# Two-stage split between directly scattered and staged late edge rows in the final pass

A Trainium2 kernel in raw Bass, reviewed for correctness before it was run.

## The reference

~~~python
import numpy as np
import jax
import jax.numpy as jnp
def _softmax(x, axis=-1):
    return jax.nn.softmax(x, axis=axis)
def _gelu(x):
    return jax.nn.gelu(x, approximate=True)
def _silu(x):
    return jax.nn.silu(x)
def _sigmoid(x):
    return jax.nn.sigmoid(x)
def _layernorm(x, axis=-1, eps=1e-05):
    m = jnp.mean(x, axis=axis, keepdims=True)
    v = jnp.var(x, axis=axis, keepdims=True)
    return (x - m) / jnp.sqrt(v + eps)
def _scatter_add(tgt, idx, src, axis=0):
    return tgt.at[idx].add(src)
def _segment_sum(src, seg, n):
    return jax.ops.segment_sum(src, seg, n)
kernel_name = 'mk_gnn_resnorm_d2_gnn_r64_06a3cc'
def setup_inputs(seed: int=0):
    np.random.seed(seed)
    _w = jnp.asarray
    def _rec_inputs():
        import jax
        import jax.numpy as jnp
        _gk = jax.random.key(seed)
        x = -0.0008691 + 1 * jax.random.normal(jax.random.fold_in(_gk, 1), (100000, 128), jnp.float32)
        src = jax.random.randint(jax.random.fold_in(_gk, 2), (25000,), 0, 100000, jnp.int32)
        dst = jnp.minimum((100000 * jax.random.uniform(jax.random.fold_in(_gk, 3), (25000,)) ** 2.0).astype(jnp.int32), 99999)
        _o = jnp.argsort(dst, stable=True)
        src = src[_o]
        dst = dst[_o]
        return (x, src, dst)
    x, src, dst = _rec_inputs()
    def _L0_gnn_setup():
        import jax, jax.numpy as jnp
        import numpy as np
        N_ATOMS = 10000
        N_EDGES = 10000
        IN_F = 128
        OUT_F = 128
        key = jax.random.key(seed)
        k1, k2, k3, k4, k5, k6 = jax.random.split(key, 6)
        atom_features = jax.random.normal(k1, (N_ATOMS, IN_F), dtype=jnp.float32)
        edge_indices = jax.random.randint(k2, (2, N_EDGES), 0, N_ATOMS, dtype=jnp.int64)
        bm_lim = 1.0 / np.sqrt(IN_F * 2)
        bu_lim = 1.0 / np.sqrt(IN_F + OUT_F)
        W_msg = jax.random.uniform(k3, (IN_F * 2, OUT_F), jnp.float32, -bm_lim, bm_lim)
        b_msg = jax.random.uniform(k4, (OUT_F,), jnp.float32, -bm_lim, bm_lim)
        W_upd = jax.random.uniform(k5, (IN_F + OUT_F, OUT_F), jnp.float32, -bu_lim, bu_lim)
        b_upd = jax.random.uniform(k6, (OUT_F,), jnp.float32, -bu_lim, bu_lim)
        return {'atom_features': atom_features, 'edge_indices': edge_indices, 'W_msg': W_msg, 'b_msg': b_msg, 'W_upd': W_upd, 'b_upd': b_upd}
    _L0_gnn_all = _L0_gnn_setup()
    _L0_gnn_in = {k: v for k, v in _L0_gnn_all.items() if k in ('W_msg', 'b_msg', 'W_upd', 'b_upd')}
    del _L0_gnn_all
    def _L1_gnn_setup():
        import jax, jax.numpy as jnp
        import numpy as np
        N = 50000
        E = 25000
        IN = 128
        OUT = 128
        H = 4
        HD = OUT // H
        key = jax.random.key(seed)
        k1, k2, k3, k4, k5 = jax.random.split(key, 5)
        x = jax.random.normal(k1, (N, IN), dtype=jnp.float32)
        edge_index = jax.random.randint(k2, (2, E), 0, N, dtype=jnp.int64)
        W = jax.random.normal(k3, (OUT, IN), dtype=jnp.float32) * (1.0 / np.sqrt(IN))
        att_src = jax.random.normal(k4, (1, H, HD), dtype=jnp.float32) * 0.1
        att_dst = jax.random.normal(k5, (1, H, HD), dtype=jnp.float32) * 0.1
        return {'x': x, 'edge_index': edge_index, 'W': W, 'att_src': att_src, 'att_dst': att_dst}
    _L1_gnn_all = _L1_gnn_setup()
    _L1_gnn_in = {k: v for k, v in _L1_gnn_all.items() if k in ('W', 'att_src', 'att_dst')}
    del _L1_gnn_all
    return {'x': x, 'src': src, 'dst': dst, 'L0_gnn_W_msg': _L0_gnn_in['W_msg'], 'L0_gnn_b_msg': _L0_gnn_in['b_msg'], 'L0_gnn_W_upd': _L0_gnn_in['W_upd'], 'L0_gnn_b_upd': _L0_gnn_in['b_upd'], 'L1_gnn_W': _L1_gnn_in['W'], 'L1_gnn_att_src': _L1_gnn_in['att_src'], 'L1_gnn_att_dst': _L1_gnn_in['att_dst']}
def reference(x, src, dst, L0_gnn_W_msg, L0_gnn_b_msg, L0_gnn_W_upd, L0_gnn_b_upd, L1_gnn_W, L1_gnn_att_src, L1_gnn_att_dst):
    import jax
    import jax.numpy as jnp
    def _L0_gnn_ref(atom_features, edge_indices, W_msg, b_msg, W_upd, b_upd):
        import jax, jax.numpy as jnp
        import numpy as np
        N_ATOMS = 10000
        N_EDGES = 10000
        IN_F = 128
        OUT_F = 128
        src, dst = (edge_indices[0], edge_indices[1])
        edge_in = jnp.concatenate([atom_features[src], atom_features[dst]], axis=-1)
        messages = edge_in @ W_msg + b_msg
        agg = jax.ops.segment_sum(messages, dst, num_segments=atom_features.shape[0])
        upd_in = jnp.concatenate([atom_features, agg], axis=-1)
        return upd_in @ W_upd + b_upd
    def _L1_gnn_ref(x, edge_index, W, att_src, att_dst):
        import jax, jax.numpy as jnp
        import numpy as np
        N = 50000
        E = 25000
        IN = 128
        OUT = 128
        H = 4
        HD = OUT // H
        n = x.shape[0]
        loops = jnp.arange(n, dtype=edge_index.dtype)
        ei = jnp.concatenate([edge_index, jnp.stack([loops, loops])], axis=1)
        src, dst = (ei[0], ei[1])
        h = (x @ W.T).reshape(n, H, HD)
        a_src = jnp.sum(h * att_src, axis=-1)
        a_dst = jnp.sum(h * att_dst, axis=-1)
        alpha = a_src[src] + a_dst[dst]
        alpha = jax.nn.leaky_relu(alpha, negative_slope=0.2)
        m = jax.ops.segment_max(alpha, dst, num_segments=n)
        e = jnp.exp(alpha - m[dst])
        s = jax.ops.segment_sum(e, dst, num_segments=n)
        e = e / s[dst]
        msg = h[src] * (e[:, :, None] + 1.0)
        out = jax.ops.segment_sum(msg, dst, num_segments=n)
        return out.reshape(n, -1)
    edge_index = jnp.stack([src, dst])
    x = _layernorm(x + _L0_gnn_ref(x, edge_index, L0_gnn_W_msg, L0_gnn_b_msg, L0_gnn_W_upd, L0_gnn_b_upd), axis=-1)
    x = _layernorm(x + _L1_gnn_ref(x, edge_index, L1_gnn_W, L1_gnn_att_src, L1_gnn_att_dst), axis=-1)
    return x
_drawn_inputs = setup_inputs
def setup_inputs(seed=0):
    import zlib
    import numpy as np
    out = dict(_drawn_inputs(seed))
    spreads = {}
    factors = {'L0_gnn_b_msg': 8.0, 'L1_gnn_att_dst': 4.43}
    for name, (base, spread) in spreads.items():
        noise = np.random.default_rng([zlib.crc32(name.encode()), seed]).standard_normal(out[name].shape)
        drawn = base * np.exp(spread * noise) if base else spread * noise
        out[name] = jnp.asarray(drawn.astype(out[name].dtype))
    for name, factor in factors.items():
        out[name] = (out[name] * factor).astype(out[name].dtype)
    return out
~~~

## The kernel before

This version passed the check below.

Parts that the change does not touch are left out, as marked.

~~~python
from contextlib import ExitStack
import numpy as np
import concourse.bass as bass
from concourse import mybir
F32, BF16, F16, I32 = mybir.dt.float32, mybir.dt.bfloat16, mybir.dt.float16, mybir.dt.int32
ALU = mybir.AluOpType
ACT = mybir.ActivationFunctionType
AX = mybir.AxisListType
P = 128
EPS = 1e-5
ROOT_EPS = EPS ** 0.5
SLOPE = 0.2
BIG = 1e30
TINY = 1e-30
ROUND = 1.5 * 2.0 ** 30
NO_ROW = 1e6
LATE, LATE_COLS = 18, 196
SOFT_BACK1 = 2
SOFT_MAX = 10
SOFT_BACK2 = 15
SOFT_EXP = 18
SOFT_EXP2 = 20
SOFT_SUM = 21
SOFT_BACK3 = 27
SOFT_W = 30
def build(nc, x, src, dst, w_msg, b_msg, w_upd, b_upd, w_att, att_src, att_dst, out, y_rows, src_rows, node_rows, h_rows, src_cols,
          late_rows, late_idx):
    N, D = x.shape
    E = src.shape[0]
    H, HD = att_src.shape[1], att_src.shape[2]
    T = -(-E // P)
    ST = 4
    NV = T // ST
    J = 4
    GROUP = P * J
    FULL = N // GROUP
    TAIL = (N - FULL * GROUP) // J
    NG = FULL + 1
    C_MORE = range(2, NV, 5)
    B_LESS = range(3, NV - 4, 5)
    B0 = NV
    C0 = B0 + NV - len(B_LESS)
    D0 = C0 + NV + len(C_MORE)
    D_DENSE = NG - D0
    assert D_DENSE < NV
    assert D == P and T == NV * ST and N == FULL * GROUP + TAIL * J and NG == 4 * NV
    assert T * P - E < T and NV % 4 == 1
    NU = T // 2
    A_LOOK, A_NU = 8, 40
    EARLY = P - LATE
    LP = 126
    LT = LATE * LATE_COLS // LP
    LS = -(-LT // 4)
    assert LT * LP == LATE * LATE_COLS and LATE_COLS == T and LS <= 8
    EDGES_LAST = E - (P - 1) * T
    HA, HB = D + H, D + 2 * H
    SENT = N
    x_main = x[0:FULL * GROUP, :].rearrange("(n p j) d -> n p (j d)", p=P, j=J)
    x_tail = x[FULL * GROUP:N, :].rearrange("(p j) d -> p (j d)", j=J)
    out_main = out[0:FULL * GROUP, :].rearrange("(n p j) d -> n p (j d)", p=P, j=J)
    out_tail = out[FULL * GROUP:N, :].rearrange("(p j) d -> p (j d)", j=J)
    with ExitStack() as ctx:
        def sb(name, shape, dt=F32):
            return ctx.enter_context(nc.sbuf_tensor(name, shape, dt))
        def sem(name):
            return ctx.enter_context(nc.semaphore(name))
        def sems(name, n):
            return [sem(f"{name}{k}") for k in range(n)]
        bank = ctx.enter_context(nc.psum_tensor("bank", [P, 8, 512], F32))
        rows = sb("rows", [P, T, D])
        src_i = sb("src_i", [P, T], I32)
        q_i = sb("q_i", [P, T], I32)
        place, counted, code, miss = sb("place", [P, 16]), sb("counted", [P, 16]), sb("code", [P, 8]), sb("miss", [P, 8])
        late_i, groups_due = sb("late_i", [P, LT], I32), sb("groups_due", [P, 1], I32)
        due = sb("due", [P, 1], I32)
        due_f = sb("due_f", [P, 1])
        next_first = sb("next_first", [P, 1], I32)
        same = sb("same", [P, T])
        is_last = sb("is_last", [P, T])
        not_last = sb("not_last", [P, T])
        in_first = sb("in_first", [P, T])
        in_tail = sb("in_tail", [P, T])
        dst_inner = sb("dst_inner", [P, T], I32)
        first_end = sb("first_end", [P, T])
        first_at = sb("first_at", [P, 1], I32)
        first_write = sb("first_write", [P, 1], I32)
        first_base = sb("first_base", [P, 1], I32)
        first_n = sb("first_n", [P, 2])
        first_w = sb("first_w", [P, H])
# ... lines 90 to 100 left out
        edge_w, self_w = [buf.rearrange("p h t -> p (h t)").rearrange("p (t h) -> p t h", h=H) for buf in (hE, hD)]
        dst_i, dst_read, dst_write, iota_i = [hE[:, k, :].bitcast(I32) for k in range(4)]
        key_h, key_hi, key_lo, ones_t = [hD[:, k, :] for k in range(4)]
        src_t = hC.rearrange("p h t -> p (h t)")[:, 0:2 * P]
# ... lines 105 to 158 left out
        head_mask, means = misc[:, 16:16 + H], misc[:, 32:36]
        part = y_e[:, 0, :]
        bias_f = part[:, 0:3 * D]
        rest = x1_t[:, :]
        bias_rest = rest[:, 0:3 * D]
# ... lines 164 to 172 left out
        setup_dve, setup_pe, weights_ready = sem("setup_dve"), sem("setup_pe"), sem("weights_ready")
        x_loaded, out_stored = sems("x_loaded", 4), sems("out_stored", 4)
        xt_made, xt_ready, yz_made = sem("xt_made"), sem("xt_ready"), sem("yz_made")
        stats_done, q_made, s_made, out_ready = sem("stats_done"), sem("q_made"), sem("s_made"), sem("out_ready")
# ... lines 177 to 186 left out
        h_kept, h_stored = sem("h_kept"), sem("h_stored")
        late_idx_saved, late_idx_loaded = sem("late_idx_saved"), sem("late_idx_loaded")
        late_saved, late_loaded, late_scattered = sem("late_saved"), sem("late_loaded"), sem("late_scattered")
        due_made, h_loaded, first_h_landed, tail_carried = (sem("due_made"), sems("h_loaded", 4), sem("first_h_landed"),
                                                            sem("tail_carried"))
# ... lines 192 to 207 left out
        XT_BANK, YZ_BANK = 0, 2
# ... lines 209 to 243 left out
        W_FROM, W_STEPS = 2, 16
        w_near = bank[:, 1, :].rearrange("p (k c) -> p k c", k=2)
        def w_cols(k, v):
            if v < W_FROM:
                return (edge_w, self_w)[k][:, v * ST:(v + 1) * ST, :].rearrange("p j (h u) -> p (j h) u", u=1)
            a = (v - W_FROM) % W_STEPS * ST * H
            return w_near[:, k, a:a + ST * H].rearrange("p (g u) -> p g u", u=1)
        def is_end(v):
            return isinstance(v, int) and v == NV - 1
        def before(g):
            n, u, k = g
            return (n - 1, u - 1, 3) if k == 0 else (n - 1, u, k - 1)
        def parts_of(g):
            return TAIL if isinstance(g[0], int) and g[0] == NG - 1 else P
        def prior(g):
            return None if g[0] == 0 else before(g)
        def fills(v):
            return v // 2 + 1
        def src_buf(u):
            k = u % 4
            return src_b2[:, k, :] if k < 2 else y_e[:, 1, (k - 2) * 2 * P:(k - 1) * 2 * P]
        def h_buf(v):
            return (node if v % 4 < 2 else e_t)[:, v % 2, :]
        def late_buf(k):
            return x_in[:, k, :] if k < 4 else out_st[:, k - 4, :]
        def step_cols(table, v):
            return table[:, bass.ds(v * ST * D, ST * D)]
        LAST_C = group(D0 - 1)
        block = ctx.enter_context(nc.Block())
        @block.sync
        def _(sp):
            sp.dma_start(w_top, w_msg[0:D, :]).then_inc(w_loaded, 16)
            sp.dma_start(w_bot, w_msg[D:2 * D, :]).then_inc(w_loaded, 16)
            sp.dma_start(u_x, w_upd[0:D, :]).then_inc(w_loaded, 16)
            sp.dma_start(u_a, w_upd[D:2 * D, :]).then_inc(w_loaded, 16)
            sp.dma_start(w_nat, w_att[:, :]).then_inc(w_loaded, 16)
            sp.dma_start(b_rows, b_upd.rearrange("(a d) -> a d", a=1).to_broadcast([P, D])).then_inc(w_loaded, 16)
            sp.dma_start(bm_row, b_msg.rearrange("(a d) -> a d", a=1).to_broadcast([P, D])).then_inc(w_loaded, 16)
            with nc.allow_non_contiguous_dma(reason="attention vectors as columns, 512 B each"):
                sp.dma_start(att_col[:, 0:1], att_src.rearrange("o h (c u) -> (o h c) u", u=1)).then_inc(att_loaded, 16)
                sp.dma_start(att_col[:, 1:2], att_dst.rearrange("o h (c u) -> (o h c) u", u=1)).then_inc(att_loaded, 16)
            sp.wait_ge(pool_const, 1)
            for a, b in ((0, 112), (112, P - 1)):
                sp.dma_start(src_i[a:b, :], src[a * T:b * T].rearrange("(p t) -> p t", t=T)).then_inc(src_loaded, 16)
                sp.dma_start(dst_i[a:b, :], dst[a * T:b * T].rearrange("(p t) -> p t", t=T)).then_inc(dst_loaded, 16)
            tail_edges = slice((P - 1) * T, E)
            sp.dma_start(src_i[P - 1:P, 0:EDGES_LAST], src[tail_edges].rearrange("(p t) -> p t", p=1)).then_inc(src_loaded, 16)
            sp.dma_start(dst_i[P - 1:P, 0:EDGES_LAST], dst[tail_edges].rearrange("(p t) -> p t", p=1)).then_inc(dst_loaded, 16)
            with nc.allow_non_contiguous_dma(reason="the first destination of each partition"):
                sp.dma_start(next_first[0:P - 1, :], dst[T:P * T - T + 1 + 0:T].rearrange("(p t) -> p t", t=1)
                             ).then_inc(dst_loaded, 16)
            def load_x(g):
                n, u, k = g
                if not isinstance(n, int) or n >= 4:
                    sp.wait_ge(xt_made, n - 3)
                if isinstance(n, int) and n == NG - 1:
                    sp.dma_start(x_in[0:TAIL, k, :], x_tail).then_inc(x_loaded[k], 16)
                elif isinstance(n, int):
                    sp.dma_start(x_in[:, k, :], x_main[n]).then_inc(x_loaded[k], 16)
                else:
                    sp.dma_start(x_in[:, k, :], x_main[bass.ds(n, 1)].rearrange("a p f -> (a p) f")
                                 ).then_inc(x_loaded[k], 16)
            def store_out(g):
                n, u, k = g
                sp.wait_ge(out_ready, 2 * n + 2)
                if isinstance(n, int) and n == NG - 1:
                    sp.dma_start(out_tail, out_st[0:TAIL, k, :]).then_inc(out_stored[k], 16)
                elif isinstance(n, int):
                    sp.dma_start(out_main[n], out_st[:, k, :]).then_inc(out_stored[k], 16)
                else:
                    sp.dma_start(out_main[bass.ds(n, 1)].rearrange("a p f -> (a p) f"), out_st[:, k, :]
                                 ).then_inc(out_stored[k], 16)
            def ahead(g, by=3):
                n, u, k = g
                if isinstance(n, int) and n + by >= NG:
                    return None
                return (n + by, u + (k + by) // 4, (k + by) % 4)
            def dense(g):
                if ahead(g) is not None:
                    load_x(ahead(g))
                if prior(g) is not None:
                    store_out(prior(g))
            def load_src(u):
                atleast(sp, ge_made, u - 3)
                if u == 0:
                    sp.wait_ge(src_cols_saved, 32)
                sp.dma_start(src_buf(u), src_cols[2 * u:2 * u + 2, :].rearrange("(a t) p -> a (t p)", a=1
                                                                                ).to_broadcast([P, 2 * P])
                             ).then_inc(src_b_landed[u % 4], 16)
            def step_a(v, i, s, g, first):
                if v == 4:
                    sp.wait_ge(look_ready, 1)
                    sp.dma_start(src_cols[0:P, :], src_t[:, 0:P]).then_inc(src_cols_saved, 16)
                    sp.dma_start(src_cols[P:T, :], src_t[0:T - P, P:2 * P]).then_inc(src_cols_saved, 16)
                    sp.dma_start(late_idx[:, :], dst_inner[EARLY:P, 0:LATE_COLS]).then_inc(late_idx_saved, 16)
                dense(g)
                if 0 <= v - A_LOOK + 3 < A_NU:
                    load_src(v - A_LOOK + 3)
                sp.wait_ge(ysrc_made, v + 1)
                sp.dma_start(step_cols(src_rows, v), y_src[:, s % 2, :]).then_inc(src_saved[s % 2], 16)
            for k in range(3):
                load_x((k, 0, k))
            over_steps(0, step_a)
            sp.wait_ge(late_idx_saved, 16)
            sp.dma_start(late_i[0:LP, :], late_idx.rearrange("q t -> (q t)").rearrange("(p i) -> p i", i=LT)
                         ).then_inc(late_idx_loaded, 16)
            def store_node(v, i, s):
                sp.wait_ge(x1_made, v + 1)
                sp.dma_start(node_rows[:, bass.ds(v * ST * D, ST * D)], node[:, s % 2, :]).then_inc(node_stored[s % 2], 16)
            def store_y(v, s):
                sp.wait_ge(y_made, v + 1)
                sp.dma_start(y_rows[:, bass.ds(v * ST * D, ST * D)], y_e[:, s % 2, :]).then_inc(y_stored[s % 2], 16)
            def store_h(v):
                sp.wait_ge(h_kept, v + 1)
                sp.dma_start(step_cols(h_rows, v), h_st).then_inc(h_stored, 16)
            def step_b(v, i, s, gs, first):
                for g in gs:
                    dense(g)
                if v >= 2:
                    store_h(v - 2)
                if not first:
                    store_y(v - 1, (s + 1) % 2)
                    store_node(v - 1, None, (s + 1) % 2)
            over_b_steps(step_b)
            store_h(NV - 2)
            store_y(NV - 1, 0)
            store_node(NV - 1, None, 0)
            def load_ys(v):
                atleast(sp, c3_made, v - 3)
                atleast(sp, sq2_done, v - 3)
                sp.dma_start(ring[:, v % 4, :], src_rows[:, bass.ds(v * ST * D, ST * D)]).then_inc(ys_loaded[v % 4], 16)
            sp.wait_ge(src_saved[0], 16 * (NV // 2 + 1))
            sp.wait_ge(src_saved[1], 16 * (NV // 2))
# ... lines 377 to 382 left out
            for v in range(3):
                for u in searches(v):
                    load_src(u)
            def step_c(v, i, s, gs, first):
                for u in searches(v + 3):
                    load_src(u)
                if v > 0 and v + 3 < NV:
                    load_ys(v + 3)
                for g in gs:
                    dense(g)
            over_c_steps(step_c)
            sp.wait_ge(node_stored[0], 16 * (NV // 2 + 1))
            sp.wait_ge(node_stored[1], 16 * (NV // 2))
            sp.wait_ge(h_stored, 16 * NV)
            sp.wait_ge(c3_made, NV)
            sp.wait_ge(sq2_done, NV)
            sp.wait_ge(c4_made, NV)
            def load_d(v):
                atleast(sp, total_made, v - 3)
                sp.dma_start(ring[:, v % 4, :], step_cols(node_rows, v)).then_inc(node_loaded[v % 4], 16)
                atleast(sp, parts_made, v - 3)
                sp.dma_start(h_buf(v), step_cols(h_rows, v)).then_inc(h_loaded[v % 4], 16)
            def store_sums(v):
                sp.wait_ge(summed, v * ST + ST)
                sp.dma_start(step_cols(src_rows, v), rows[:, v * ST:(v + 1) * ST, :].rearrange("p a d -> p (a d)")
                             ).then_inc(sums_stored[v % 4], 16)
            def store_late(v):
                sp.wait_ge(fin_made, v + 1)
                sp.dma_start(step_cols(late_rows, v), rows[EARLY:P, v * ST:(v + 1) * ST, :].rearrange("p a d -> p (a d)")
                             ).then_inc(late_saved, 16)
            for v in range(3):
                load_d(v)
            store_out(LAST_C)
            def step_d(v, i, s, g, done):
                if v > 0:
                    store_sums(v - 1)
                if g is not None and ahead(g) is not None:
                    load_x(ahead(g))
                if v + 3 < NV:
                    load_d(v + 3)
                if v >= 4:
                    store_late(v - 4)
                if done is not None:
                    store_out(done)
            late_tiles = late_rows.rearrange("q (t d) -> (q t) d", d=D).rearrange("(p i) d -> p (i d)", i=LT)
            def load_late():
                sp.wait_ge(late_saved, 16 * NV)
                for k in range(4):
                    sp.wait_ge(out_stored[k], 16 * (NG // 4))
                for k in range(LS):
                    w = min(4, LT - 4 * k) * D
                    sp.dma_start(late_buf(k)[0:LP, 0:w], late_tiles[:, 4 * k * D:4 * k * D + w]).then_inc(late_loaded, 16)
            over_d_steps(step_d)
            store_sums(NV - 1)
            for v in range(NV - 4, NV):
                store_late(v)
            load_late()
        @block.gpsimd
        def _(pool):
            pool.memset(src_i[:, :], 0)
            pool.memset(dst_i, SENT)
            pool.memset(next_first[:, :], 2 * SENT)
            pool.iota(first_base[:, :], pattern=[[0, 1]], base=-1, channel_multiplier=T).then_inc(pool_const, 1)
            pool.memset(ones_f[:, :], 1.0)
            pool.memset(ones_b[:, :], 1.0)
            pool.memset(ones_t, 1.0)
# ... lines 449 to 462 left out
            pool.wait_ge(src_loaded, 48)
            last_node, last_edge = pool.to_reg(N - 1), pool.to_reg(P * T - 1)
            def gather(table, idx, t, dest, landed):
                pool.indirect_dma_start(dest, None, table, bass.IndirectOffsetOnAxis(ap=idx[:, t:t + 1], axis=0)
                                        ).then_inc(landed, 16)
            def tile_of(buf, k, j):
# ... lines 469 to 486 left out
            for v in range(NV):
                gather_dst(v)
            pool.wait_ge(y_stored[0], 16 * (NV // 2 + 1))
            pool.wait_ge(y_stored[1], 16 * (NV // 2))
            for v in range(NV):
                k = v % 4
                pool.wait_ge(q_made_rows, v // 2 + 1)
                pool.wait_ge(ys_loaded[k], 16 * (v // 4 + 1))
                for j in range(ST):
                    t = v * ST + j
                    pool.indirect_dma_start(tile_of(ring, k, j), None, y_rows.rearrange("p (t d) -> (p t) d", d=D),
                                            bass.IndirectOffsetOnAxis(ap=q_i[:, t:t + 1], axis=0),
                                            bounds_check=last_edge, oob_is_err=False).then_inc(ds_landed[k], 16)
            pool.wait_ge(node_stored[0], 16 * (NV // 2 + 1))
            pool.wait_ge(node_stored[1], 16 * (NV // 2))
            pool.wait_ge(h_stored, 16 * NV)
            pool.wait_ge(ge_made, NU)
            for dest, table, landed in ((first_x1, node_rows, first_x1_landed), (first_h, h_rows, first_h_landed)):
                pool.indirect_dma_start(dest, None, table.rearrange("p (t d) -> (p t) d", d=D),
                                        bass.IndirectOffsetOnAxis(ap=first_at[:, :], axis=0)).then_inc(landed, 16)
            pool.wait_ge(due_made, 1)
            stores_due = pool.value_load(groups_due[EARLY - 1:EARLY, 0:1], min_val=16, max_val=16 * (NG // 4))
            for k in range(4):
                pool.wait_ge(out_stored[k], stores_due)
            pool.tensor_tensor(due_f[:, :], ident[:, 0:1], ident[:, 0:1], ALU.subtract)
            for v in range(NV):
                if v == NV - 1:
                    for k in range(4):
                        pool.wait_ge(sums_stored[k], 16 * ((NV - 1 - k) // 4 + 1))
                    pool.indirect_dma_start(first_sum, None, src_rows.rearrange("p (t d) -> (p t) d", d=D),
                                            bass.IndirectOffsetOnAxis(ap=first_at[:, :], axis=0)
                                            ).then_inc(first_sum_landed, 16)
                pool.wait_ge(fin_made, v + 1)
                for j in range(ST):
                    t = v * ST + j
                    pool.indirect_dma_start(out[:, :], bass.IndirectOffsetOnAxis(ap=dst_inner[0:EARLY, t:t + 1], axis=0),
                                            rows[0:EARLY, t, :], None, bounds_check=last_node, oob_is_err=False
                                            ).then_inc(out_scattered, 16)
            pool.wait_ge(late_idx_loaded, 16)
            for k in range(LS):
                pool.wait_ge(late_loaded, 16 * LS)
                for i in range(4 * k, min(4 * k + 4, LT)):
                    pool.indirect_dma_start(out[:, :], bass.IndirectOffsetOnAxis(ap=late_i[0:LP, i:i + 1], axis=0),
                                            late_buf(k)[0:LP, (i % 4) * D:(i % 4 + 1) * D], None, bounds_check=last_node,
                                            oob_is_err=False).then_inc(late_scattered, 16)
            pool.wait_ge(first_fin, 1)
            pool.indirect_dma_start(out[:, :], bass.IndirectOffsetOnAxis(ap=first_write[:, :], axis=0), first_out, None,
                                    bounds_check=last_node, oob_is_err=False).then_inc(first_scattered, 16)
            pool.wait_ge(out_scattered, 16 * T)
            pool.wait_ge(late_scattered, 16 * LT)
            pool.wait_ge(first_scattered, 16)
        @block.tensor
        def _(pe):
            pe.wait_ge(pool_const, 8)
            pe.wait_ge(w_loaded, 7 * 16)
            pe.wait_ge(setup_dve, 1)
            pe.transpose(bank[:, 0, 0:P], w_top, ident[:, :])
            pe.transpose(bank[:, 0, P:2 * P], w_bot, ident[:, :])
# ... lines 545 to 568 left out
            def make_yz(g):
# ... lines 570 to 572 left out
                for half in range(2):
# ... lines 574 to 576 left out
                    for j in range(2):
                        r = (2 * half + j) * P
                        mm = pe.matmul(bank[0:parts, b, j * 256:j * 256 + 256], x_t[:, k % 2, r:r + parts], w_yz[:, :],
                                       start=False, stop=True, skip_group_check=True)
                    mm.then_inc(yz_made, 1)
            def transpose4(b, buf):
# ... lines 583 to 589 left out
            def a2(v, s):
# ... lines 591 to 596 left out
                for j in range(ST):
                    c = slice(j * P, (j + 1) * P)
                    pe.matmul(bank[:, b, c], e_t[:, s % 2, c], w_yz[:, 0:D], start=False, stop=True, skip_group_check=True)
                    mm = pe.matmul(bank[:, b + 1, c], e_t[:, s % 2, c], w_m1[:, :], start=False, stop=True,
                                   skip_group_check=True)
                mm.then_inc(a2_made, 1)
# ... lines 603 to 612 left out
            def look_up(u):
# ... lines 614 to 619 left out
                for a in range(2):
                    c = a * (T + 4)
                    pe.matmul(bank[:, look_bank(u), c:c + T + 1], ge[:, u % 2, a * P:(a + 1) * P], look[:, 0, :],
                              start=True, stop=False)
                    mm = pe.matmul(bank[:, look_bank(u), c:c + T + 1], ge[:, u % 2, a * P:(a + 1) * P], look[:, 1, :],
                                   start=False, stop=True)
                mm.then_inc(look_made, 1)
            def step_a(v, i, s, g, first):
                transpose_x(g)
                if prior(g) is not None:
# ... lines 630 to 661 left out
            def e4(v):
# ... lines 663 to 666 left out
                mm.then_inc(e4_made, 1)
            def step_b(v, i, s, gs, first):
                for g in gs:
                    transpose_x(g)
# ... lines 671 to 696 left out
            def c4(v, k):
# ... lines 698 to 704 left out
                mm.then_inc(c4_made, 1)
            def step_c(v, i, s, gs, first):
                g = gs[0]
                transpose_x(g)
# ... lines 709 to 735 left out
            def total_terms(v, s):
# ... lines 737 to 739 left out
                pe.matmul(bank[:, 4 + s, :], ident[:, :], rows[:, v * ST:(v + 1) * ST, :].rearrange("p a d -> p (a d)"),
                          start=False, stop=True).then_inc(total_made, 1)
            def step_d(v, i, s, g, done):
                if g is not None:
# ... lines 744 to 750 left out
            over_d_steps(step_d)
            pe.matmul(bank[:, 1, 0:D], carry_from[:, :], rows[:, T - 1, :], start=True, stop=False).then_inc(tail_carried, 1)
            pe.wait_ge(first_x1_landed, 16)
            pe.matmul(bank[:, 1, 0:D], ident[:, :], first_x1, start=False, stop=False)
            pe.wait_ge(first_self_made, 1)
            pe.matmul(bank[:, 1, 0:D], ident[:, :], first_self, start=False, stop=False)
            pe.wait_ge(first_sum_landed, 16)
            pe.matmul(bank[:, 1, 0:D], ident[:, :], first_sum, start=False, stop=True).then_inc(first_total, 1)
        @block.scalar
        def _(act):
# ... lines 761 to 779 left out
            def keep_ysrc(v, i, s):
                act.wait_ge(a2_made, v + 1)
                atleast(act, src_saved[s % 2], 16 * (fills(v) - 1))
                nc.scalar.copy(y_src[:, s % 2, :], bank[:, 4, :]).then_inc(ysrc_made, 1)
            def step_a(v, i, s, g, first):
                if prior(g) is not None:
                    dense_stats(prior(g))
# ... lines 787 to 808 left out
            def keep_h(v):
# ... lines 810 to 813 left out
                nc.scalar.copy(h_st.rearrange("p (b j c) -> p b j c", b=2, j=2),
                               bank[:, 4:6, 0:2 * HB].rearrange("p b (j c) -> p b j c", c=HB)[:, :, :, 0:D]).then_inc(h_kept, 1)
            def step_b(v, i, s, gs, first):
                if v >= 2:
                    keep_h(v - 2)
# ... lines 819 to 831 left out
            def keep_c3(v, k):
                act.wait_ge(c3_made, v + 1)
                atleast(act, c4_made, v - 1)
                nc.scalar.copy(e_t[:, k, :], bank[:, 1, :]).then_inc(yt_ready, 1)
            def step_c(v, i, s, gs, first):
                if not first:
                    keep_c3(v - 1, (s + 1) % 2)
# ... lines 839 to 900 left out
        def _(dve):
# ... lines 902 to 911 left out
            def make_masks():
# ... lines 913 to 931 left out
                mask_step(v_.scalar_tensor_tensor(dst_write, not_last[:, :], float(2 * N), dst_i, ALU.mult, ALU.add))
                v_.tensor_scalar(groups_due[:, :], due[:, :], 16.0, 16.0, ALU.mult, ALU.add).then_inc(due_made, 1)
                v_.tensor_tensor(key_h, key_h, is_last[:, :], ALU.mult)
                v_.scalar_tensor_tensor(dst_inner[:, :], in_first[:, :], float(2 * N), dst_write, ALU.mult, ALU.add)
# ... lines 936 to 1017 left out
            def scan_tile(v, s, j):
                t = v * ST + j
                got = bank[:, 5, j * D:(j + 1) * D]
                if isinstance(t, int) and t == 0:
                    v_.tensor_copy(rows[:, 0, :], got).then_inc(scanned, 1)
                    return
                dve.wait_ge(scanned, t)
                v_.scalar_tensor_tensor(rows[:, bass.ds(t, 1), :].rearrange("p a d -> p (a d)"),
                                        rows[:, bass.ds(t - 1, 1), :].rearrange("p a d -> p (a d)"),
                                        same[:, bass.ds(t, 1)], got, ALU.mult, ALU.add).then_inc(scanned, 1)
            def make_keys(v):
                if v == 1:
# ... lines 1030 to 1034 left out
                    mask_step(v_.tensor_copy(diff16, ident[:, :]))
                    v_.tensor_tensor(diff16[:, 1:P], ident[:, 1:P], ident[:, 0:P - 1], ALU.subtract).then_inc(keys_made, 1)
                if v == 3:
                    dve.wait_ge(look_pe, 1)
# ... lines 1039 to 1061 left out
            def name_rows(m):
# ... lines 1063 to 1070 left out
                v_.scalar_tensor_tensor(q_i[:, t0:t1], code[:, 0:w], float(-T - 1), miss[:, 0:w], ALU.add, ALU.add
                                        ).then_inc(q_made_rows, 1)
            def step_a(v, i, s, g, first):
                keep_xt(g)
                if prior(g) is not None:
# ... lines 1076 to 1136 left out
            def stored_before(v, i, s):
                return v // 2
            def step_b(v, i, s, gs, first):
                for g in gs:
                    keep_xt(g)
# ... lines 1142 to 1173 left out
            def spread_terms():
                dve.wait_ge(a_kept, NV)
                soft(v_.tensor_tensor(heads(hA), node_a[:, H:2 * H, :], bc(is_last), ALU.mult))
                soft(back_scan(hA, None), wait=False)
                assert chain["soft"] == SOFT_BACK1
                dve.wait_ge(soft_dve, chain["soft"])
# ... lines 1180 to 1218 left out
            def end_of_four(u):
                if u % 4 == 3 or u == NU - 1:
                    name_rows(u // 4)
            def step_c(v, i, s, gs, first):
                g = gs[0]
                now, later = searches(v), searches(v + 1)
# ... lines 1225 to 1265 left out
            for h in range(H):
                last = v_.tensor_scalar(rest[:, h * P:(h + 1) * P], ident[:, :], hB[:, h, T - 1:T], None, ALU.mult)
            soft(last, wait=False)
            assert chain["soft"] == SOFT_MAX
            v_.tensor_scalar(junk[:, :], back_from[:, :], BIG, -BIG, ALU.mult, ALU.add).then_inc(masks_chain, 1)
# ... lines 1271 to 1280 left out
            soft(v_.tensor_tensor(heads(hA), heads(hE), bc(is_last), ALU.mult))
            soft(back_scan(hA, None), wait=False)
            assert chain["soft"] == SOFT_BACK2
            dve.wait_ge(soft_dve, chain["soft"])
            dve.wait_ge(soft_pe, 3)
            soft(v_.tensor_copy(carry4[:, :], bank[:, 4, 0:H]))
            soft(add_carry(hA, in_tail))
            soft(v_.tensor_tensor(heads(hB), heads(hD), heads(hA), ALU.subtract), wait=False)
            assert chain["soft"] == SOFT_EXP
            soft(v_.tensor_tensor(heads(hC), heads(hC), heads(hA), ALU.subtract))
            soft(v_.tensor_scalar(heads(hC), heads(hC), 0.0, None, ALU.min), wait=False)
            assert chain["soft"] == SOFT_EXP2
            dve.wait_ge(soft_act, 1)
            for h in range(H):
                last = v_.tensor_tensor_scan(hA[:, h, :], same[:, :], hB[:, h, :], 0.0, ALU.mult, ALU.add)
            soft(last, wait=False)
            assert chain["soft"] == SOFT_SUM
            dve.wait_ge(soft_dve, chain["soft"])
# ... lines 1299 to 1304 left out
            soft(v_.tensor_tensor(heads(hA), heads(hD), bc(is_last), ALU.mult))
            soft(back_scan(hA, None), wait=False)
            assert chain["soft"] == SOFT_BACK3
            dve.wait_ge(soft_dve, chain["soft"])
# ... lines 1309 to 1314 left out
            def first_step(ins, wait=True):
                chain["first"] += 1
                ins.then_inc(first_chain, 1)
                if wait:
                    dve.wait_ge(first_chain, chain["first"])
            def first_weights():
                soft(v_.tensor_tensor(heads(hB), self_w.rearrange("p t h -> p h t"), bc(first_end), ALU.mult))
# ... lines 1322 to 1335 left out
            def edge_sum(v, j):
                t = v * ST + j
                dve.wait_ge(weighted, v + 1)
                if isinstance(t, int) and t == 0:
                    v_.tensor_copy(junk[:, 0:1], ident[:, 0:1]).then_inc(summed, 1)
                    return
# ... lines 1342 to 1358 left out
            def moments_of(b):
# ... lines 1360 to 1362 left out
                v_.tensor_tensor(cv_sum[:, k, :], bn6[:, k, :, 2], bn6[:, k, :, 5], ALU.add)
                v_.tensor_tensor(m_diff[:, k, :], bn6[:, k, :, 1], bn6[:, k, :, 4], ALU.subtract).then_inc(diff_made, 1)
                dve.wait_ge(diff_made, b + 1)
                v_.scalar_tensor_tensor(m_sq[:, k, :], m_diff[:, k, :], 0.25, m_diff[:, k, :], ALU.mult, ALU.mult
# ... lines 1367 to 1378 left out
            def step_d(v, i, s, g, done):
                edge_sum(v, 0)
                if v < 3:
# ... lines 1382 to 1393 left out
                    return
                if v >= 5 and v % 2 == 1:
                    scales(batch(v - 2))
                edge_sum(v, 1)
# ... lines 1398 to 1423 left out
            v_.tensor_tensor(first_mv[:, 1:2], first_bn[:, 2:3], first_bn[:, 5:6], ALU.add)
            first_step(v_.tensor_tensor(first_mv[:, 5:6], first_bn[:, 1:2], first_bn[:, 4:5], ALU.subtract))
            first_step(v_.scalar_tensor_tensor(first_mv[:, 5:6], first_mv[:, 5:6], 0.25, first_mv[:, 5:6], ALU.mult, ALU.mult))
            first_step(v_.scalar_tensor_tensor(first_mv[:, 1:2], first_mv[:, 1:2], 1.0 / D, first_mv[:, 5:6], ALU.mult, ALU.add),
                       wait=False)
            dve.wait_ge(first_root_done, 1)
            first_step(v_.reciprocal(first_mv[:, 3:4], first_mv[:, 2:3]))
            first_step(v_.scalar_tensor_tensor(first_mv[:, 4:5], first_mv[:, 0:1], -0.5, first_mv[:, 3:4], ALU.mult, ALU.mult),
                       wait=False)
_INS = ["x", "src", "dst", "L0_gnn_W_msg", "L0_gnn_b_msg", "L0_gnn_W_upd", "L0_gnn_b_upd", "L1_gnn_W", "L1_gnn_att_src",
        "L1_gnn_att_dst"]
def kernel(**inputs):
    import concourse.bacc as bacc
    from concourse.bass_utils import run_bass_kernel_spmd
    nc = bacc.Bacc("TRN2", target_bir_lowering=False, num_devices=1)
    arrays, args = {}, []
    for name in _INS:
        a = np.ascontiguousarray(inputs[name])
        arrays[f"in_{name}"] = a
        args.append(nc.dram_tensor(f"in_{name}", a.shape, mybir.dt.from_np(a.dtype), kind="ExternalInput").ap())
    n, d = inputs["x"].shape
    tiles = -(-inputs["src"].shape[0] // P)
    out = nc.dram_tensor("out", (n, d), F32, kind="ExternalOutput").ap()
    y_rows = nc.dram_tensor("y_rows", (P, tiles * d), F32, kind="Internal").ap()
    src_rows = nc.dram_tensor("src_rows", (P, tiles * d), F32, kind="Internal").ap()
    node_rows = nc.dram_tensor("node_rows", (P, tiles * d), F32, kind="Internal").ap()
    h_rows = nc.dram_tensor("h_rows", (P, tiles * d), F32, kind="Internal").ap()
    src_cols = nc.dram_tensor("src_cols", (tiles, P), F32, kind="Internal").ap()
    late_rows = nc.dram_tensor("late_rows", (LATE, LATE_COLS * d), F32, kind="Internal").ap()
    late_idx = nc.dram_tensor("late_idx", (LATE, LATE_COLS), I32, kind="Internal").ap()
    build(nc, *args, out, y_rows, src_rows, node_rows, h_rows, src_cols, late_rows, late_idx)
    result = run_bass_kernel_spmd(nc, [arrays], core_ids=[0])
    return result.results[0]["out"]
~~~

## The change

The last pass scatters finished edge rows into `out`, but only where the dense stores of the same nodes have already landed; rows of the highest partitions are staged in `late_rows` and scattered at the end. The fixed split of 110 early and 18 late partitions becomes a table, `EARLY_FROM`: 110 partitions go directly from step 0, and 120 from step 28, when more dense groups have been stored. The staged set shrinks from 3528 rows to 2688, so the tail needs 21 scatters of 128 rows instead of 28 of 126. The staging tables become flat row lists, with one sub-block per stage.

~~~diff
--- before.py
+++ after.py
@@ -13,9 +13,10 @@
 BIG = 1e30
 TINY = 1e-30
 ROUND = 1.5 * 2.0 ** 30
 NO_ROW = 1e6
-LATE, LATE_COLS = 18, 196
+EARLY_FROM = ((0, 110), (28, 120))
+LATE_N = 2688
 SOFT_BACK1 = 2
 SOFT_MAX = 10
 SOFT_BACK2 = 15
 SOFT_EXP = 18
@@ -46,13 +47,16 @@
     assert D == P and T == NV * ST and N == FULL * GROUP + TAIL * J and NG == 4 * NV
     assert T * P - E < T and NV % 4 == 1
     NU = T // 2
     A_LOOK, A_NU = 8, 40
-    EARLY = P - LATE
-    LP = 126
-    LT = LATE * LATE_COLS // LP
+    LP = P
+    LT = LATE_N // LP
     LS = -(-LT // 4)
-    assert LT * LP == LATE * LATE_COLS and LATE_COLS == T and LS <= 8
+    late_parts, at = [], 0
+    for (v0, early), v1 in zip(EARLY_FROM, [v for v, _ in EARLY_FROM[1:]] + [NV]):
+        late_parts.append((v0, v1, early, at))
+        at += (P - early) * (v1 - v0) * ST
+    assert at == LATE_N == LT * LP and LS <= 8
     EDGES_LAST = E - (P - 1) * T
     HA, HB = D + H, D + 2 * H
     SENT = N
     x_main = x[0:FULL * GROUP, :].rearrange("(n p j) d -> n p (j d)", p=P, j=J)
@@ -263,8 +267,14 @@
             k = u % 4
             return src_b2[:, k, :] if k < 2 else y_e[:, 1, (k - 2) * 2 * P:(k - 1) * 2 * P]
         def h_buf(v):
             return (node if v % 4 < 2 else e_t)[:, v % 2, :]
+        def late_part(v):
+            return [part for part in late_parts if part[0] <= v < part[1]][0]
+        def late_of(table, part):
+            v0, v1, early, first = part
+            w = (v1 - v0) * ST
+            return table[first:first + (P - early) * w, :].rearrange("(q t) d -> q (t d)", t=w)
         def late_buf(k):
             return x_in[:, k, :] if k < 4 else out_st[:, k - 4, :]
         def step_cols(table, v):
             return table[:, bass.ds(v * ST * D, ST * D)]
@@ -334,19 +344,21 @@
                 if v == 4:
                     sp.wait_ge(look_ready, 1)
                     sp.dma_start(src_cols[0:P, :], src_t[:, 0:P]).then_inc(src_cols_saved, 16)
                     sp.dma_start(src_cols[P:T, :], src_t[0:T - P, P:2 * P]).then_inc(src_cols_saved, 16)
-                    sp.dma_start(late_idx[:, :], dst_inner[EARLY:P, 0:LATE_COLS]).then_inc(late_idx_saved, 16)
+                    for part in late_parts:
+                        v0, v1, early, first = part
+                        sp.dma_start(late_of(late_idx, part), dst_inner[early:P, v0 * ST:v1 * ST]).then_inc(late_idx_saved, 16)
                 dense(g)
                 if 0 <= v - A_LOOK + 3 < A_NU:
                     load_src(v - A_LOOK + 3)
                 sp.wait_ge(ysrc_made, v + 1)
                 sp.dma_start(step_cols(src_rows, v), y_src[:, s % 2, :]).then_inc(src_saved[s % 2], 16)
             for k in range(3):
                 load_x((k, 0, k))
             over_steps(0, step_a)
-            sp.wait_ge(late_idx_saved, 16)
-            sp.dma_start(late_i[0:LP, :], late_idx.rearrange("q t -> (q t)").rearrange("(p i) -> p i", i=LT)
+            sp.wait_ge(late_idx_saved, 16 * len(late_parts))
+            sp.dma_start(late_i[0:LP, :], late_idx.rearrange("(p i) u -> p (i u)", i=LT)
                          ).then_inc(late_idx_loaded, 16)
             def store_node(v, i, s):
                 sp.wait_ge(x1_made, v + 1)
                 sp.dma_start(node_rows[:, bass.ds(v * ST * D, ST * D)], node[:, s % 2, :]).then_inc(node_stored[s % 2], 16)
@@ -407,10 +419,11 @@
                 sp.dma_start(step_cols(src_rows, v), rows[:, v * ST:(v + 1) * ST, :].rearrange("p a d -> p (a d)")
                              ).then_inc(sums_stored[v % 4], 16)
             def store_late(v):
                 sp.wait_ge(fin_made, v + 1)
-                sp.dma_start(step_cols(late_rows, v), rows[EARLY:P, v * ST:(v + 1) * ST, :].rearrange("p a d -> p (a d)")
-                             ).then_inc(late_saved, 16)
+                part = late_part(v)
+                sp.dma_start(step_cols(late_of(late_rows, part), v - part[0]),
+                             rows[part[2]:P, v * ST:(v + 1) * ST, :].rearrange("p a d -> p (a d)")).then_inc(late_saved, 16)
             for v in range(3):
                 load_d(v)
             store_out(LAST_C)
             def step_d(v, i, s, g, done):
@@ -423,9 +436,9 @@
                 if v >= 4:
                     store_late(v - 4)
                 if done is not None:
                     store_out(done)
-            late_tiles = late_rows.rearrange("q (t d) -> (q t) d", d=D).rearrange("(p i) d -> p (i d)", i=LT)
+            late_tiles = late_rows.rearrange("(p i) d -> p (i d)", i=LT)
             def load_late():
                 sp.wait_ge(late_saved, 16 * NV)
                 for k in range(4):
                     sp.wait_ge(out_stored[k], 16 * (NG // 4))
@@ -504,13 +517,17 @@
             for dest, table, landed in ((first_x1, node_rows, first_x1_landed), (first_h, h_rows, first_h_landed)):
                 pool.indirect_dma_start(dest, None, table.rearrange("p (t d) -> (p t) d", d=D),
                                         bass.IndirectOffsetOnAxis(ap=first_at[:, :], axis=0)).then_inc(landed, 16)
             pool.wait_ge(due_made, 1)
-            stores_due = pool.value_load(groups_due[EARLY - 1:EARLY, 0:1], min_val=16, max_val=16 * (NG // 4))
-            for k in range(4):
-                pool.wait_ge(out_stored[k], stores_due)
-            pool.tensor_tensor(due_f[:, :], ident[:, 0:1], ident[:, 0:1], ALU.subtract)
+            def wait_for_dense(early):
+                stores_due = pool.value_load(groups_due[early - 1:early, 0:1], min_val=16, max_val=16 * (NG // 4))
+                for k in range(4):
+                    pool.wait_ge(out_stored[k], stores_due)
+                pool.tensor_tensor(due_f[:, :], ident[:, 0:1], ident[:, 0:1], ALU.subtract)
             for v in range(NV):
+                v0, _, early, _ = late_part(v)
+                if v == v0:
+                    wait_for_dense(early)
                 if v == NV - 1:
                     for k in range(4):
                         pool.wait_ge(sums_stored[k], 16 * ((NV - 1 - k) // 4 + 1))
                     pool.indirect_dma_start(first_sum, None, src_rows.rearrange("p (t d) -> (p t) d", d=D),
@@ -518,10 +535,10 @@
                                             ).then_inc(first_sum_landed, 16)
                 pool.wait_ge(fin_made, v + 1)
                 for j in range(ST):
                     t = v * ST + j
-                    pool.indirect_dma_start(out[:, :], bass.IndirectOffsetOnAxis(ap=dst_inner[0:EARLY, t:t + 1], axis=0),
-                                            rows[0:EARLY, t, :], None, bounds_check=last_node, oob_is_err=False
+                    pool.indirect_dma_start(out[:, :], bass.IndirectOffsetOnAxis(ap=dst_inner[0:early, t:t + 1], axis=0),
+                                            rows[0:early, t, :], None, bounds_check=last_node, oob_is_err=False
                                             ).then_inc(out_scattered, 16)
             pool.wait_ge(late_idx_loaded, 16)
             for k in range(LS):
                 pool.wait_ge(late_loaded, 16 * LS)
@@ -1448,9 +1465,9 @@
     src_rows = nc.dram_tensor("src_rows", (P, tiles * d), F32, kind="Internal").ap()
     node_rows = nc.dram_tensor("node_rows", (P, tiles * d), F32, kind="Internal").ap()
     h_rows = nc.dram_tensor("h_rows", (P, tiles * d), F32, kind="Internal").ap()
     src_cols = nc.dram_tensor("src_cols", (tiles, P), F32, kind="Internal").ap()
-    late_rows = nc.dram_tensor("late_rows", (LATE, LATE_COLS * d), F32, kind="Internal").ap()
-    late_idx = nc.dram_tensor("late_idx", (LATE, LATE_COLS), I32, kind="Internal").ap()
+    late_rows = nc.dram_tensor("late_rows", (LATE_N, d), F32, kind="Internal").ap()
+    late_idx = nc.dram_tensor("late_idx", (LATE_N, 1), I32, kind="Internal").ap()
     build(nc, *args, out, y_rows, src_rows, node_rows, h_rows, src_cols, late_rows, late_idx)
     result = run_bass_kernel_spmd(nc, [arrays], core_ids=[0])
     return result.results[0]["out"]
~~~

## The check

The check is the build for the chip, then a run in the instruction-level simulator with its race detector on. The run must end, and the outputs must be finite and agree with the reference within bounds. The ways it can end:

A. it passes
B. a data race: two accesses to the same memory (SBUF, PSUM or DRAM) that nothing orders, a PSUM bank conflict among them
C. a semaphore race: a wait that different increments can meet, or an increment or clear that is not ordered with a wait and can change what the wait sees
D. deadlock or hang: instructions wait on each other for ever, whether the build finds the cycle, the simulator stops, or the run times out
E. NaN or inf turns up in an output or on the way
F. wrong values: finite, but they differ from the reference by more than the check allows
G. a read of memory that was never written or still holds another tile's data, or an access out of bounds
H. the build refuses the kernel: no space, an operand or instruction that the hardware rules do not allow, or a check of the builder such as low-precision accumulation
I. the chip stops the program with an error

## The review, before the run

Sizes: T=196, NV=49, NG=196. B_LESS has 9 entries and C_MORE 10, so C0=89 and D0=148, which leaves 48 dense groups for the last pass.

**Staging layout.** The parts are (0,28,110,0) with 18·112=2016 rows and (28,49,120,2016) with 8·84=672 rows. The sum is 2688=21·128, so the assertion holds with LT=21 and LS=6.
- `late_of(late_rows, part)` is [18,14336] or [8,10752]. The last slice, v=48, covers 20·512 to 10752, exactly the end.
- Its source `rows[part[2]:P, ...]` is [18,512] or [8,512], so shapes agree.
- The index stores are [18,112] and [8,84]. Rows and indices use the same flat order, and both are read back as `(p i)` with i=21, so index and row stay paired.
- Every staged row and index is written before it is read. For each column, direct and late partitions together cover 0..127 once.
- The merge of t with a trailing dimension of size 1 stays contiguous.

**Semaphore counts.**
- `late_idx_saved` gets two DMAs, 32, and the wait is `16 * len(late_parts)`.
- `late_saved` still gets 49 stores against `16 * NV`.
- `late_loaded` gets 6 loads against 96.
- `late_scattered` gets 21 scatters against 336.
- `out_scattered` still gets 196 scatters.

**Buffers used again.** `late_buf(0..5)` is x_in 0..3 and out_st 0..1, a subset of the earlier use. It is filled only after all four `out_stored[k]` reach 784. The last load has width `min(4, 21-20)*D`, and the scatter loop stops at LT. `late_i` is now filled on all 128 partitions.

**Scatter against dense store on `out`.** This is the central ordering. Destinations are sorted, so partition early-1 bounds all lower ones.
- Partition 109 ends near edge 21560. With the squared draw that is a node near 74400, `due` is about 36 and the wait is 592, covering groups 0..147.
- Partition 119 ends near edge 23520, a node near 88500. The wait is about 704, covering groups 0..175.
- The columns that gain partitions 110..119 start at v=28, behind `if v == v0: wait_for_dense(early)`.
- `groups_due` is a full [P,1] column, and both loads come after `due_made`. The bound of 784 covers any node.
- Scatters already overlapped stores of later groups in the passing version, so that kind of overlap is not new.

**Deadlock.** Group 175 is dense work of step 27. The visible SP load and store paths wait on nothing from Pool's scatter loop. `first_x1` and `first_h` are gathered before the first dense wait. `first_sum` is gathered at v=48 and needed only in PE's closing matmuls. The new wait can delay Pool but closes no cycle.

**Python scope.** In SP's `step_a`, unpacking overwrites the parameter `first`, which is not used afterwards. `part` is local in each new use and does not disturb `part = y_e[:, 0, :]`. The last-pass v is an int, since `sums_stored[v % 4]` already indexes a list. No visible reference to EARLY, LATE or LATE_COLS remains; only the omitted lines could hold one.

**Least trusted place.** `pool.tensor_tensor(due_f[:, :], ident[:, 0:1], ident[:, 0:1], ALU.subtract)` now runs twice and writes the same bytes, with no semaphore from the first to the second. The waits between them, `fin_made` and `out_stored`, come from other producers. A detector that demands a semaphore for write after write on one engine would flag it. The kernel itself puts `mask_step` between two overlapping writes of `diff16`.

Against that, each Q7 core writes its own 16 partitions in instruction order. The Trainium skill's "GPSIMD Engine Reference" warns only of a Pool instruction reading partitions that a different core wrote. Both writes store the same zeros, nothing visible reads `due_f` afterwards, and 112 scatters lie between them. This is the one suspicion that no line of code closes.

Numerics are unchanged: the same rows reach the same nodes.

Chances: A 0.73, B 0.15, C 0.03, D 0.02, E 0.01, F 0.02, G 0.01, H 0.03, I 0.00.

Forecast: A.

## The result

The version failed with a data race.

~~~text
RaceCondition: Single-core race (core 0)
WRITE(due_f) without proper synchronization with prior op WRITE(due_f) which is Pool instruction #611, but this WRITE is only synchronized with Pool instructions through #20.
Prior Instruction I-3603 :  PL TensorTensor wait:S[out_stored3]>=R[Pool_tmp_load_groups_due_3590] out=[dt.float32@due_f_set:[[1, 128], [1, 1]]] in=[dt.float32@ident_set:[[128, 128], [1, 1]], dt.float32@ident_set:[[128, 128], [1, 1]]] op=AluOpType.subtract 
Current Instruction I-3757 :  PL TensorTensor wait:S[out_stored3]>=R[Pool_tmp_load_groups_due_3744] out=[dt.float32@due_f_set:[[1, 128], [1, 1]]] in=[dt.float32@ident_set:[[128, 128], [1, 1]], dt.float32@ident_set:[[128, 128], [1, 1]]] op=AluOpType.subtract 
~~~

## The repair

A later version passed the same check. Against the failing version:

~~~diff
--- before.py
+++ after.py
@@ -71,19 +71,19 @@
         def sems(name, n):
             return [sem(f"{name}{k}") for k in range(n)]
         bank = ctx.enter_context(nc.psum_tensor("bank", [P, 8, 512], F32))
         rows = sb("rows", [P, T, D])
         src_i = sb("src_i", [P, T], I32)
         q_i = sb("q_i", [P, T], I32)
         place, counted, code, miss = sb("place", [P, 16]), sb("counted", [P, 16]), sb("code", [P, 8]), sb("miss", [P, 8])
         late_i, groups_due = sb("late_i", [P, LT], I32), sb("groups_due", [P, 1], I32)
         due = sb("due", [P, 1], I32)
-        due_f = sb("due_f", [P, 1])
+        due_f = sb("due_f", [P, len(EARLY_FROM)])
         next_first = sb("next_first", [P, 1], I32)
         same = sb("same", [P, T])
         is_last = sb("is_last", [P, T])
         not_last = sb("not_last", [P, T])
         in_first = sb("in_first", [P, T])
         in_tail = sb("in_tail", [P, T])
         dst_inner = sb("dst_inner", [P, T], I32)
         first_end = sb("first_end", [P, T])
         first_at = sb("first_at", [P, 1], I32)
@@ -512,27 +512,27 @@
                                             bounds_check=last_edge, oob_is_err=False).then_inc(ds_landed[k], 16)
             pool.wait_ge(node_stored[0], 16 * (NV // 2 + 1))
             pool.wait_ge(node_stored[1], 16 * (NV // 2))
             pool.wait_ge(h_stored, 16 * NV)
             pool.wait_ge(ge_made, NU)
             for dest, table, landed in ((first_x1, node_rows, first_x1_landed), (first_h, h_rows, first_h_landed)):
                 pool.indirect_dma_start(dest, None, table.rearrange("p (t d) -> (p t) d", d=D),
                                         bass.IndirectOffsetOnAxis(ap=first_at[:, :], axis=0)).then_inc(landed, 16)
             pool.wait_ge(due_made, 1)
-            def wait_for_dense(early):
+            def wait_for_dense(n, early):
                 stores_due = pool.value_load(groups_due[early - 1:early, 0:1], min_val=16, max_val=16 * (NG // 4))
                 for k in range(4):
                     pool.wait_ge(out_stored[k], stores_due)
-                pool.tensor_tensor(due_f[:, :], ident[:, 0:1], ident[:, 0:1], ALU.subtract)
+                pool.tensor_tensor(due_f[:, n:n + 1], ident[:, 0:1], ident[:, 0:1], ALU.subtract)
             for v in range(NV):
                 v0, _, early, _ = late_part(v)
                 if v == v0:
-                    wait_for_dense(early)
+                    wait_for_dense(late_parts.index(late_part(v)), early)
                 if v == NV - 1:
                     for k in range(4):
                         pool.wait_ge(sums_stored[k], 16 * ((NV - 1 - k) // 4 + 1))
                     pool.indirect_dma_start(first_sum, None, src_rows.rearrange("p (t d) -> (p t) d", d=D),
                                             bass.IndirectOffsetOnAxis(ap=first_at[:, :], axis=0)
                                             ).then_inc(first_sum_landed, 16)
                 pool.wait_ge(fin_made, v + 1)
                 for j in range(ST):
                     t = v * ST + j
~~~

## Which parts matter

Each of these was run through the same check:

- only the part of the repair at lines 80 to 80 (from `due_f = sb("due_f", [P, 1])`) of the failing version: was refused by the build ("AssertionError: tensor_tensor free size mismatch: AP[0] has 2 elements per partition, AP[1] has 1 elements per partition /   line 1471, in kernel: build(nc, *args, out, y_rows, src_rows, node_rows, h_rows, src_cols, late_rows, late_idx) /   line 453, in build: @block.gpsimd")
- the repair without its part at lines 80 to 80 (from `due_f = sb("due_f", [P, 1])`) of the failing version: was refused by the build ("IndexError: slice (Some(1), Some(2), None) for dimension 1 is out of range [0, 1] for [128, 1] /   line 1471, in kernel: build(nc, *args, out, y_rows, src_rows, node_rows, h_rows, src_cols, late_rows, late_idx) /   line 453, in build: @block.gpsimd")
- the repair without its part at lines 525 to 525 (from `pool.tensor_tensor(due_f[:, :], ident[:, 0:1], ident[:, 0:1], ALU.subt`) of the failing version: was refused by the build ("AssertionError: tensor_tensor free size mismatch: AP[0] has 2 elements per partition, AP[1] has 1 elements per partition /   line 1471, in kernel: build(nc, *args, out, y_rows, src_rows, node_rows, h_rows, src_cols, late_rows, late_idx) /   line 453, in build: @block.gpsimd")

## Why

The change turned a piece of straight-line Pool code into a helper, `wait_for_dense(early)`. It is called from the scatter loop under `if v == v0:`. `EARLY_FROM` has two stages, starting at steps 0 and 28, so the helper runs twice. Each run ends with `pool.tensor_tensor(due_f[:, :], ident[:, 0:1], ident[:, 0:1], ALU.subtract)`. In the passing version that line ran once. Now two Pool instructions write the whole [128, 1] tensor `due_f`.

The tool names the pair. The prior instruction is I-3603, whose wait uses `Pool_tmp_load_groups_due_3590`. The current one is I-3757, with `Pool_tmp_load_groups_due_3744`. The helper is called at v=0 and v=28, so these are the first and second calls.

Nothing tells the second write that the first has completed:
- The first write carries no `then_inc`, so no semaphore records its completion.
- The second write carries the wait `S[out_stored3]>=R[...]`. `out_stored` is incremented by SP's stores to `out`.
- Between the two, Pool waits on `fin_made` and on `out_stored`. By the tool's message, neither wait carries the completion of Pool's first write.
- Trips v=0 to 27 issue 28·4 = 112 scatters. They increment `out_scattered`, which Pool waits on only at the very end, in `pool.wait_ge(out_scattered, 16 * T)`.

That agrees with the message: the prior write is Pool instruction #611, while the current one "is only synchronized with Pool instructions through #20". For these two Pool writes the detector did not take program order on the engine as ordering. It wanted a wait that follows from the earlier instruction's completion.

The repair declares `due_f = sb("due_f", [P, len(EARLY_FROM)])`, passes the stage's index as `n`, and writes `due_f[:, n:n + 1]`. The first call then writes column 0 and the second column 1. No byte is written by both, so the pair no longer conflicts. This removes the shared location; it adds no ordering between the two instructions. None is needed, since the two instructions write different columns and neither depends on the other's result.

The runs of parts separate little, because all three were refused by the build before the race detector could judge them:
- Widening `due_f` alone leaves `due_f[:, :]` with two elements against one.
- The repair without the widening slices column 1 of a one-column tensor.
- The repair without the changed `tensor_tensor` line hits the same two-against-one mismatch.

They show that the wider tensor and the per-stage column must go together. The edits to the helper's signature and its call only carry `n`, and they were not tried apart. A semaphore on the first write with a wait before the second would be another route, not run.

The staging layout, the `late_idx_saved` count, the `late_parts` arithmetic and the two-stage dense waits were left as they were, and the repaired version passed. None of them is at fault in itself: what failed is the `due_f` write that ends each dense wait.

The evidence does not settle which instruction #20 is. Nor does it show what the `due_f` write is for. In the message it is the instruction that carries the last `out_stored` wait, and no printed line reads its result afterwards.

## On a chip

Very probably only the checker objects: by the code, both instructions store the same difference of `ident[:, 0:1]` with itself, so the order in which they land cannot change the bytes. The Trainium skill's "GPSIMD Engine Reference" says each Q7 core serves its own 16 partitions of every instruction and takes the next one after finishing its share; its warning concerns reads of partitions that another core wrote. No chip run is shown.

## The review in hindsight

The review named the exact line and the right cause, gave B 0.15, and still chose A. It wrote of two writes "with no semaphore from the first to the second" and ended with "This is the one suspicion that no line of code closes". That should have decided the forecast.

The step that went wrong is the paragraph opening "Against that, each Q7 core writes its own 16 partitions in instruction order". It argues that the chip would not be harmed: same zeros, no later reader, 112 scatters in between. The check includes a race detector, which here asked whether the accesses were synchronized, not whether the bytes differ. The 112 scatters supply no wait, because `out_scattered` is waited on only at the end of Pool's program.

The code held a hint, though not proof, of what the detector wants. On DVE, an engine with one in-order stream, the kernel chains dependent instructions with semaphores: `first_step` does `ins.then_inc(first_chain, 1)` and then, unless called with `wait=False`, `dve.wait_ge(first_chain, chain["first"])`. Those steps read what an earlier one wrote, so they say less about two equal writes; nearer is the `mask_step` between two writes of `diff16`, which the review itself cited. The passing version ran the `due_f` write once, so its pass said nothing about a second one.

The staging arithmetic and the semaphore counts were right; the repair left them untouched and passed.

## What to carry to other kernels

When straight-line code becomes a helper or moves into a loop, list every buffer it writes and ask what orders the second write after the first, scratch and dummy outputs included. This race detector did not accept program order on the Pool engine, and equal values did not excuse the overlap. Waits on other producers' semaphores do not help unless they follow from the earlier instruction's completion. A separate column for each call removed the conflict here without any new semaphore.
